# A change to a kernel

A Trainium2 kernel in Tile. Each change is traced through the code before it is run; then its result is given, and at the end why.

## The inputs

From the reference program:

~~~python
kernel_name = 'mk_adj_resnorm_d2_adj_128_08a8eb'
_drawn_inputs = setup_inputs
def setup_inputs(seed: int = 0):
    np.random.seed(seed)
    _w = jnp.asarray
    def _rec_inputs():
        import jax
        import jax.numpy as jnp
        _gk = jax.random.key(seed)
        x = -0.000929 + 1 * jax.random.normal(jax.random.fold_in(_gk, 1), (2708, 128), jnp.float32)
        _w = (1.0 + jnp.arange(2708, dtype=jnp.float32)) ** -0.5
        _w = _w / _w.mean()
        _pij = jnp.clip(0.00590842 * _w[:, None] * _w[None, :], 0.0, 1.0)
        _a = jax.random.uniform(jax.random.fold_in(_gk, 2), (2708, 2708)) < _pij
        _af = _a.astype(jnp.float32)
        adj = _af
        return x, adj
    x, adj = _rec_inputs()
    def _L0_gnn_setup():
        import jax, jax.numpy as jnp
        import numpy as np
        N, D = (8192, 128)
        EDGE_PROB = 0.005
        COS_EPS = 1e-08
        key = jax.random.key(seed)
        kx, ka = jax.random.split(key)
        x = jax.random.normal(kx, (N, D), dtype=jnp.float32)
        adj = (jax.random.uniform(ka, (N, N)) < EDGE_PROB).astype(jnp.float32)
        return {'t': jnp.float32(0.0), 'x': x, 'adj': adj, 'alpha': jnp.float32(0.5), 'beta': jnp.float32(1.0)}
    _L0_gnn_all = _L0_gnn_setup()
    _L0_gnn_in = {k: v for k, v in _L0_gnn_all.items() if k in ('t', 'alpha', 'beta', )}
    del _L0_gnn_all
    def _L1_gnn_setup():
        import jax, jax.numpy as jnp
        import numpy as np
        N_NODE = 4096
        N_FEA_IN = 128
        N_FEA_OUT = 128
        key = jax.random.key(seed)
        k_x, k_a, k_w, k_att = jax.random.split(key, 4)
        stdv_w = 1.0 / np.sqrt(N_FEA_OUT)
        stdv_a = 1.0 / np.sqrt(2 * N_FEA_OUT)
        X = jax.random.normal(k_x, (N_NODE, N_FEA_IN), dtype=jnp.float32)
        A = jax.random.uniform(k_a, (N_NODE, N_NODE), dtype=jnp.float32)
        W = jax.random.uniform(k_w, (N_FEA_IN, N_FEA_OUT), minval=-stdv_w, maxval=stdv_w, dtype=jnp.float32)
        a = jax.random.uniform(k_att, (1, 2 * N_FEA_OUT), minval=-stdv_a, maxval=stdv_a, dtype=jnp.float32)
        return {'X': X, 'A': A, 'W': W, 'a': a}
    _L1_gnn_all = _L1_gnn_setup()
    _L1_gnn_in = {k: v for k, v in _L1_gnn_all.items() if k in ('W', 'a', )}
    del _L1_gnn_all
    return {
        "x": x,
        "adj": adj,
        "L0_gnn_t": _L0_gnn_in["t"],
        "L0_gnn_alpha": _L0_gnn_in["alpha"],
        "L0_gnn_beta": _L0_gnn_in["beta"],
        "L1_gnn_W": _L1_gnn_in["W"],
        "L1_gnn_a": _L1_gnn_in["a"],
    }
def setup_inputs(seed=0):
    import zlib
    import numpy as np
    out = dict(_drawn_inputs(seed))
    spreads = {}
    factors = {}
    for name, (base, spread) in spreads.items():
        noise = np.random.default_rng([zlib.crc32(name.encode()), seed]).standard_normal(out[name].shape)
        drawn = base * np.exp(spread * noise) if base else spread * noise
        out[name] = jnp.asarray(drawn.astype(out[name].dtype))
    for name, factor in factors.items():
        out[name] = (out[name] * factor).astype(out[name].dtype)
    return out
~~~

## The kernel

This version passes the check below. Parts that the changes do not touch are left out, as marked.

~~~python
from contextlib import ExitStack
import concourse.bass as bass
import concourse.tile as tile
from concourse import mybir
from concourse.bass import ts
from concourse.masks import make_identity
from concourse._compat import with_exitstack
F32 = mybir.dt.float32
AF = mybir.ActivationFunctionType
ALU = mybir.AluOpType
AX = mybir.AxisListType
PSUM = bass.MemoryType.PSUM
P = 128
N = 2708
D = 128
NB = (N + P - 1) // P
NP = NB * P
LAST = N - (NB - 1) * P
SW = 512
NS = (N + SW - 1) // SW
LN_EPS = 1e-5
# ... lines 22 to 30 stand in the diff
KEPT = 3
LIMIT = 16.0
STEEP = 30.0
@with_exitstack
def grouped(
    ctx: ExitStack,
    tc: tile.TileContext,
    x: bass.AP,
    adj: bass.AP,
    adj_t: bass.AP,
    alpha: bass.AP,
    beta: bass.AP,
# ... lines 43 to 48 stand in the diff
    def pool(name, bufs=1, space=None, side="left", stack=ctx):
        kw = {"space": space} if space else {}
        return stack.enter_context(
            tc.tile_pool(name=name, bufs=bufs, side=side, reuse_waits="tile", **kw)
        )
    const = pool("const")
    small = pool("small", 4)
    def width(s):
        return min(SW, N - s * SW)
    def blocks(s):
        return min(SW // P, NB - s * (SW // P))
    def valid(ib):
        return LAST if ib == NB - 1 else P
    x_rows = x.rearrange("(b p) d -> p b d", p=P)
    late = pool("late", side="right")
    l0 = ExitStack()
    lps = ExitStack()
    lp = pool("lp", side="right", stack=lps)
    x_sb = lp.tile([P, NB, D], F32, name="x_sb")
    parts = ((0, 4), (4, NB))
    for b0, b1 in parts:
        nc.sync.dma_start(x_sb[:, b0:b1, :], x_rows[:, b0:b1, :])
    ident = const.tile([P, P], F32, name="ident")
    make_identity(nc, ident)
    ones = const.tile([P, P], F32, name="ones")
    nc.gpsimd.memset(ones, 1.0)
    eps = const.tile([P, 1], F32, name="eps")
    nc.gpsimd.memset(eps, LN_EPS)
    w_sb = const.tile([P, D], F32, name="w_sb")
    nc.scalar.dma_start(w_sb, w)
    a_sb = const.tile([P, 2], F32, name="a_sb")
    nc.scalar.dma_start(a_sb, a_t)
    beta_sb = const.tile([P, 1], F32, name="beta_sb")
    nc.scalar.dma_start(beta_sb, beta.to_broadcast([P, 1]))
# ... lines 83 to 85 left out
    nc.scalar.dma_start(sig, alpha.to_broadcast([P, 1]))
    nc.scalar.activation(sig, sig, AF.Exp, scale=-1.0)
    nc.vector.tensor_scalar(sig, sig, 1.0, None, ALU.add)
    nc.vector.reciprocal(sig, sig)
    wa_bc = const.tile([P, 2, P], F32, name="wa_bc")
    def counted(name, pattern, base, step, size):
        t = const.tile([P, size], F32, name=name)
# ... lines 93 to 97 left out
    col = counted("col", [[1, P]], 0, 0, P)
    bound_no = counted("bound_no", [[1, Q]], 1, 0, Q)
    node = counted("node", [[P, NB]], 0, 1, NB)
    pad = const.tile([P, NB], F32, name="pad")
    nc.vector.tensor_scalar(pad, node, N - 0.5, 1e6, ALU.is_gt, ALU.mult)
    from_n = const.tile([P, NB], F32, name="from_n")
    nc.vector.tensor_scalar(from_n, node, float(-N), None, ALU.add)
    after_node = const.tile([P, 2], F32, name="after_node")
    nc.vector.tensor_scalar(after_node, node[:, 0:2], 1.0, None, ALU.add)
    after = const.tile([P, P], F32, name="after")
    nc.gpsimd.affine_select(
        out=after, in_=ones, compare_op=ALU.is_gt, fill=0.0, base=0,
        pattern=[[1, P]], channel_multiplier=-1,
    )
    going = const.tile([P, NG, NB], F32, name="going")
    nc.gpsimd.memset(going, 1.0)
    nc.gpsimd.memset(going[:, :, 0], 0.0)
    row0, row1, rest, head = (
        const.tile([P, 1], F32, name=n) for n in ("row0", "row1", "rest", "head")
    )
    nc.vector.tensor_scalar(row0, node[:, 0:1], 0.0, None, ALU.is_equal)
# ... lines 119 to 126 stand in the diff
        at = small.tile([P, 1], F32, tag="at", name="at")
        nc.vector.tensor_scalar(
            at, node[:, 0:1], 32.0 * q + 1, 0.25, ALU.is_equal, ALU.mult
        )
        nc.vector.tensor_tensor(floor, floor, at, ALU.add)
    deg = const.tile([P, NB], F32, name="deg")
    dis = const.tile([P, NB], F32, name="dis")
    live = const.tile([P, NB], F32, name="live")
    cnt = const.tile([P, NS, 2, 2], F32, name="cnt")
    theta = const.tile([P, 2], F32, name="theta")
    ntheta = const.tile([P, 2], F32, name="ntheta")
    latest = {}
    def pinned(engine, op, *args, **kwargs):
        with ExitStack() as e:
            if engine in latest:
                e.enter_context(tc.issue_after(latest[engine].ins))
            latest[engine] = op(*args, **kwargs)
    strict = []
    def mm(op, *args, **kwargs):
        if strict:
# ... lines 147 to 152 stand in the diff
        return t.unsqueeze(1).to_broadcast([P, m, n])
    def to_rows(acc, v, nb, ps):
        t = lp.tile([P, SW], F32, tag="to_rows", name="tr_sb", bufs=2)
        if v < nb * P:
            nc.gpsimd.memset(t[:, v : nb * P], 0.0)
        nc.scalar.copy(t[:, :v], acc[:, :v])
        rows = ps.tile([P, SW // P, P], F32, tag="tp", name="tr_ps")
        for b in range(nb):
            mm(nc.tensor.transpose, rows[:, b, :], t[:, ts(b, P)], ident)
        return rows
    def layernorm_stats(h, nb):
# ... lines 164 to 178 stand in the diff
    strip_b = pool("strip_b", stack=l0)
    def load_strip(s, pl, pieces=2):
        v = width(s)
        t = pl.tile([P, NB, v if s == NS - 1 else SW], F32, tag="strip", name=f"strip{s}")
        src = adj_t[:, s * SW : s * SW + v].rearrange("(b p) i -> p b i", p=P)
        for k in range(pieces):
            h0, h1 = NB * k // pieces, NB * (k + 1) // pieces
            nc.sync.dma_start(t[:, h0:h1, :v], src[:, h0:h1, :])
        return t
    att = lp.tile([P, NB, D], F32, name="att")
    nc.vector.tensor_scalar(att, x_sb, sig, -1.0, ALU.mult, ALU.mult)
    order = (2, 3, 4, 5, 0, 1)
    strips = {}
    pss = ExitStack()
    ps_acc = pool("ps_acc", 2, PSUM, stack=pss)
    ps_tp = pool("ps_tp", 2, PSUM, stack=pss)
    with ExitStack() as es:
        pa = pool("pa", stack=es)
        pz = pool("pz", 4, stack=es)
        pn = pool("pn", 2, stack=es)
        ps_mm = pool("ps_mm", 4, PSUM, stack=es)
# ... lines 200 to 202 left out
        xn = pn.tile([P, NB, P], F32, tag="row", name="xn")
        xn_t = pa.tile([P, NP], F32, name="xn_t")
        ss = small.tile([P, NB], F32, tag="ss", name="ss", bufs=1)
        strips[order[0]] = load_strip(order[0], strip_a, 4)
        for b0, b1 in parts:
            xs, r = x_sb[:, b0:b1, :], ss[:, b0:b1]
            nc.vector.tensor_tensor(xn[:, b0:b1, :], xs, xs, ALU.mult)
            nc.vector.tensor_reduce(r, xn[:, b0:b1, :], AX.X, ALU.add)
# ... lines 211 to 216 left out
        for s in range(NS):
            nb = blocks(s)
            tp = ps_tp.tile([P, SW // P, P], F32, tag="tp", name="xn_ps")
# ... lines 220 to 231 left out
        def attended(s, acc, total):
            v, nb = width(s), blocks(s)
            sums = ps_tp.tile([P, SW // P, P], F32, tag="tp", name="sums")
# ... lines 235 to 241 left out
            rows = to_rows(acc, v, nb, ps_tp)
            for b in range(nb):
                ib = s * 4 + b
# ... lines 245 to 248 left out
        wt_ps = ps_mm.tile([P, SW], F32, tag="mm", name="wt_ps")
# ... lines 250 to 252 left out
        wa_ps = ps_mm.tile([P, SW], F32, tag="mm", name="wa_ps")
# ... lines 254 to 258 left out
        spread_ps = ps_mm.tile([P, SW], F32, tag="mm", name="spread_ps")
# ... lines 260 to 271 left out
        for b, far, op in ((0, -100.0, ALU.is_lt), (1, 100.0, ALU.is_gt)):
            edge = pa.tile([P, 1], F32, name=f"edge{b}")
            lim = 0.5 if b == 0 else Q - 1.5
# ... lines 275 to 281 left out
        for n, s in enumerate(order):
            v, nb = width(s), blocks(s)
            st = strips[s]
# ... lines 285 to 288 left out
            acc = ps_acc.tile([P, SW], F32, tag="acc", name="att_acc")
# ... lines 290 to 293 left out
            for jb in range(NB):
                sim = ps_mm.tile([P, SW], F32, tag="mm", name="sim")
# ... lines 296 to 310 left out
                nc.gpsimd.tensor_tensor(
                    total[:r, :v], total[:r, :v], p_t[:r, :v], ALU.add
# ... lines 313 to 318 left out
                if n == NS - 1 and jb == 11:
                    nc.vector.tensor_scalar(live, deg, 0.0, None, ALU.is_gt)
                    nc.vector.tensor_scalar(dis, deg, 1.0, None, ALU.max)
                    nc.scalar.activation(dis, dis, AF.Sqrt)
                    nc.vector.reciprocal(dis, dis)
                if n == NS - 1 and jb in (15, 18, 20, 21):
                    b0 = 0 if jb == 15 else scaled
                    scaled = jb + 1 if jb == NB - 1 else jb - 1
                    xs = x_sb[:, b0:scaled, :]
                    nc.vector.tensor_tensor(
                        xs, xs,
                        dis[:, b0:scaled].unsqueeze(2).to_broadcast([P, scaled - b0, D]),
                        ALU.mult,
                    )
            ended = (s, acc, total)
    es = ExitStack()
    strip_c = pool("strip_c", stack=l0)
    nat = pool("nat", 3, stack=l0)
    work2 = pool("work2", 2, stack=es)
    ps_tot = pool("ps_tot", 1, PSUM, side="right", stack=l0)
    ps_mm = pool("ps_mm2", 2, PSUM, stack=es)
    x1 = late.tile([P, NB, D], F32, name="x1")
    sc_p = late.tile([P, NB], F32, name="sc_p")
    sr_p = late.tile([P, NB], F32, name="sr_p")
    sr_b = late.tile([P, NP], F32, name="sr_b")
    low = late.tile([P, NB], F32, name="low")
# ... lines 345 to 351 stand in the diff
    early = KEPT * SW // 4
    def total_early(kb):
        a = nat.tile([P, KEPT * SW], F32, tag="nat", name="nat")
        nc.gpsimd.dma_start(a, adj_t[ts(kb, P), : KEPT * SW])
        for q in range(4):
            mm(
                nc.tensor.matmul, tot[32 * q : 32 * q + 32, 0, :early], e2_w[:, kb, :],
                a[:, q * early : (q + 1) * early],
                start=(kb == 0), stop=(kb == NB - 1),
                tile_position=(0, 32 * q), skip_group_check=True,
            )
    def total_kept(kb):
        for q in range(NS - KEPT):
            s = KEPT + q
            mm(
                nc.tensor.matmul, tot[32 * q : 32 * q + 32, 1, : width(s)], e2_w[:, kb, :],
                strips[s][:, kb, : width(s)],
                start=(kb == 0), stop=(kb == NB - 1),
                tile_position=(0, 32 * q), skip_group_check=True,
            )
# ... lines 372 to 379 stand in the diff
    others = [(total_early, kb) for kb in range(10, NB)]
    def fill(pattern):
# ... lines 382 to 387 stand in the diff
    for s in range(NS):
        v, nb = width(s), blocks(s)
        if 2 <= s + 1 < NS - 1:
            strips[s + 1] = load_strip(s + 1, homes[s + 1])
        st = strips[s]
        acc = ps_acc.tile([P, SW], F32, tag="acc", name="dif_acc")
        for jb in range(NB):
            nc.tensor.matmul(
                acc[:, :v],
                x_sb[:, jb, :],
                st[:, jb, :v],
                start=(jb == 0),
                stop=(jb == NB - 1),
            )
        if s == 0:
            attended(*ended)
        if s == NS - 1:
            strict.append(s)
        rows = to_rows(acc, v, nb, ps_tp)
# ... lines 407 to 414 stand in the diff
        for b in range(nb):
            ib = s * 4 + b
            normalized(x1[:, ib, :], h, mv, rstd, b, valid(ib))
        wide = nb * P
        if strict:
            fill("ekkk")
        tp = ps_tp.tile([P, SW // P, P], F32, tag="tp", name="x1_ps")
# ... lines 422 to 429 stand in the diff
        for k, lim, op in ((1, ntheta, ALU.is_ge), (0, theta, ALU.is_le)):
            pb = ps_mm.tile([P, SW], F32, tag="mm", name="sb_ps")
            mm(
                nc.tensor.matmul, pb[:, :wide], wa_bc[:, k, :], x1_t[:, :wide],
                start=True, stop=True,
# ... lines 435 to 456 stand in the diff
                nc.tensor.matmul, pn[:, b, :], x1_t[:, ts(b, P)], w_sb,
# ... lines 458 to 464 stand in the diff
        )
# ... lines 466 to 472 stand in the diff
    l1 = ExitStack()
    tab = pool("tab", side="right", stack=l1)
    sort = ExitStack()
    tmp = pool("tmp", side="right", stack=sort)
# ... lines 477 to 538 stand in the diff
        dve(
            "tensor_tensor_scan",
            run.rearrange("p g b -> p (g b)"), going.rearrange("p g b -> p (g b)"),
            hot.rearrange("p g b -> p (g b)"), 0.0, ALU.mult, ALU.add,
        )
        of = tab.tile([P, NG], F32, name=name + "_of")
        dve("tensor_copy", of, run[:, :, NB - 1])
        ahead = ps_x.tile([P, SW], F32, tag="ahead", name="ahead", bufs=2)
# ... lines 547 to 624 stand in the diff
    def gather_xw(g):
        nc.gpsimd.indirect_dma_start(
            out=xws[:, g, :],
            out_offset=None,
            in_=xw_d[:, :],
            in_offset=bass.IndirectOffsetOnAxis(ap=j_no[:, g : g + 1], axis=0),
# ... lines 631 to 646 stand in the diff
    tails = flow.tile([P, NG, N - TAIL], F32, name="tails")
    ps_num = pool("ps_num", 3, PSUM, stack=l1)
# ... lines 649 to 676 stand in the diff
    logs, nums = {}, {}
    def log_of(g, i0, i1):
        return tails[:, g, :] if i0 == TAIL else logs[g][:, i0:i1]
    def multiply(g, s, i0, i1):
        num = nums[g, s] = ps_num.tile([P, SW], F32, tag="num", name="num")
        mm(
            nc.tensor.matmul, num[:, : i1 - i0], wt[:, g, :], ring[g % RING][:, i0:i1],
            start=True, stop=True,
        )
    def carry(g, s, i0, i1):
        if g + 1 < NG:
            dve(
                "tensor_copy", ring[(g + 1) % RING][:2, i0:i1], nums[g, s][:2, : i1 - i0]
            )
    def log(g, s, i0, i1):
        num = nums.pop((g, s))
        pinned(
            "ACT", nc.scalar.activation, log_of(g, i0, i1), num[:, : i1 - i0], AF.Ln,
            bias=head, scale=rest,
        )
    def divide(g, i0, i1):
        t = log_of(g, i0, i1)
        dve(
            "scalar_tensor_tensor", t, sr_b[:, i0:i1], nc_s[:, g : g + 1], t,
            ALU.max, ALU.subtract,
        )
        pinned("ACT", nc.scalar.activation, t, t, AF.Exp, bias=c_s[:, g : g + 1])
    def weigh(g, s, i0, i1):
        mm(
            nc.tensor.matmul, accs[s][:, : i1 - i0], xws[:, g, :], log_of(g, i0, i1),
            start=(g == 0), stop=(g == NG - 1),
        )
    ready = []
    def some(n):
        for _ in range(min(n, len(ready))):
# ... lines 712 to 719 stand in the diff
            logs[g] = flow.tile([P, TAIL], F32, tag="q", name="q", bufs=4)
        for k, item in enumerate(work[n]):
            if n == 0 or k > 2:
# ... lines 723 to 741 stand in the diff
        for g in pair:
            divide(g, 0, half)
            divide(g, half, TAIL)
            divide(g, TAIL, N)
        for item in ahead:
            carry(*item)
        ready = [item for item in work[n] if item[1] < NS - 1]
# ... lines 749 to 758 stand in the diff
    mt = turn.tile([P, NB * P], F32, tag="t", name="mt")
    nc.gpsimd.memset(mt[:, N:], 0.0)
    for s, i0, i1 in strips_m:
        eng = nc.vector.tensor_copy if s % 2 else nc.scalar.copy
        eng(mt[:, i0:i1], accs[s][:, : i1 - i0])
    def rows_of(t, b0, n):
        rows = ps_num.tile([P, SW // P, P], F32, tag="num", name="rows")
        for b in range(n):
            nc.tensor.transpose(rows[:, b, :], t[:, ts(b, P)], ident)
        return rows
    for b0 in range(0, NB, 4):
        n = min(4, NB - b0)
        rows = rows_of(mt[:, b0 * P :], b0, n)
        nc.vector.tensor_tensor(
            m_sb[:, b0 : b0 + n, :], rows[:, :n, :], over(back[:, b0 : b0 + n], n, D), ALU.mult
        )
    lens = tab.tile([P, 2 * NG], F32, name="lens")
    nc.vector.tensor_copy(lens[:, :NG], k_of)
    nc.vector.tensor_copy(lens[:, NG:], j_of)
    lens_ps = ps_num.tile([P, SW], F32, tag="num", name="lens_ps")
    nc.tensor.matmul(lens_ps[:, : 2 * NG], ones, lens, start=True, stop=True)
    no = tab.tile([P, 4], F32, name="no")
    nc.vector.tensor_reduce(no[:, 0:1], lens_ps[:, : 2 * NG], AX.X, ALU.max)
    nc.vector.tensor_scalar(no[:, 0:1], no[:, 0:1], G + 0.5, None, ALU.is_gt)
    nc.vector.tensor_reduce(no[:, 1:2], lens_ps[:, NG : 2 * NG], AX.X, ALU.add)
    nc.vector.tensor_scalar(no[:, 1:2], no[:, 1:2], float(N), None, ALU.not_equal)
    wild = tab.tile([P, 3], F32, name="wild")
    for k, src in enumerate((sr_p, sc_p)):
        nc.vector.tensor_reduce(
            wild[:, k : k + 1], src, AX.X, ALU.max, apply_absolute_value=True
        )
    nc.vector.tensor_scalar(wild[:, 2:3], beta_sb, LIMIT / STEEP, None, ALU.mult)
# ... lines 791 to 795 left out
    no_ps = ps_num.tile([P, SW], F32, tag="num", name="no_ps")
# ... lines 797 to 805 left out
    for p0, p1 in PARTS:
# ... lines 807 to 824 left out
        nb = (w_ + P - 1) // P
        ib = p0 // P
# ... lines 827 to 829 left out
        for acc, (h0, h1) in zip(hacc, hs):
            nc.scalar.copy(ht[:, h0:h1], acc[:, : h1 - h0])
        hh = hp.tile([P, 8, D], F32, tag="hh", name="hh")
        for b0 in range(0, nb, 4):
            n = min(4, nb - b0)
            rows = rows_of(ht[:, b0 * P :], b0, n)
# ... lines 836 to 838 left out
        mv, rstd = layernorm_stats(hh, nb)
# ... lines 840 to 861 left out
):
    nc = tc.nc
    const = ctx.enter_context(tc.tile_pool(name="const", bufs=1))
    work = ctx.enter_context(tc.tile_pool(name="work", bufs=2))
    small = ctx.enter_context(tc.tile_pool(name="small", bufs=4))
    strip_a = ctx.enter_context(tc.tile_pool(name="strip_a", bufs=1))
    ps_mm = ctx.enter_context(tc.tile_pool(name="ps_mm", bufs=3, space=PSUM))
    ps_acc = ctx.enter_context(tc.tile_pool(name="ps_acc", bufs=2, space=PSUM))
    ps_tp = ctx.enter_context(tc.tile_pool(name="ps_tp", bufs=3, space=PSUM))
    def width(s):
        return min(SW, N - s * SW)
# ... lines 873 to 876 left out
    ident = const.tile([P, P], F32, name="ident")
# ... lines 878 to 888 left out
    nc.scalar.activation(sig, sig, AF.Exp, scale=-1.0)
# ... lines 890 to 893 left out
    att = const.tile([P, NB, D], F32, tag="att_den", name="att", bufs=2)
    deg = const.tile([P, NB], F32, name="deg")
    dis = const.tile([P, NB], F32, name="dis")
# ... lines 897 to 918 left out
        rows = ps_tp.tile([P, SW // P, P], F32, tag="tp", name="tr_ps")
# ... lines 920 to 923 left out
        mv = small.tile([P, SW // P, 2], F32, tag="mv", name="mv")
        for b in range(nb):
            st = small.tile([P, 6], F32, tag="st", name="st")
            nc.vector.bn_stats(st, h[:, b, :])
            nc.vector.bn_aggr(mv[:, b, :], st)
        rstd = small.tile([P, SW // P], F32, tag="rstd", name="rstd")
# ... lines 930 to 934 left out
    with tc.tile_pool(name="pa", bufs=1) as pa, tc.tile_pool(
        name="pz", bufs=3
    ) as pz, tc.tile_pool(name="pt", bufs=2) as pt:
# ... lines 938 to 950 left out
            tp = ps_tp.tile([P, SW // P, P], F32, tag="tp", name="xn_ps")
# ... lines 952 to 970 left out
                    sim = ps_mm.tile([P, SW], F32, tag="mm", name="sim")
# ... lines 972 to 989 left out
                    tp = ps_tp.tile([P, SW // P, P], F32, tag="tp", name="p_ps")
# ... lines 991 to 999 left out
            acc = ps_acc.tile([P, SW], F32, tag="acc", name="att_acc")
# ... lines 1001 to 1027 left out
    late = ctx.enter_context(tc.tile_pool(name="late", bufs=1))
    work2 = ctx.enter_context(tc.tile_pool(name="work2", bufs=2))
    x1 = late.tile([P, NB, D], F32, name="x1")
    xw = late.tile([P, NB, D], F32, name="xw")
    sc_p = late.tile([P, NB], F32, name="sc_p")
    sr_p = late.tile([P, NB], F32, name="sr_p")
# ... lines 1034 to 1039 left out
    for s in range(NS):
        v, nb = width(s), blocks(s)
        st = strip(s)
        acc = ps_acc.tile([P, SW], F32, tag="acc", name="dif_acc")
# ... lines 1044 to 1051 left out
        rows = to_rows(acc, v, nb)
# ... lines 1053 to 1059 left out
        mv, rstd = layernorm_stats(h, nb)
# ... lines 1061 to 1067 left out
        wide = nb * P
        tp = ps_tp.tile([P, SW // P, P], F32, tag="tp", name="x1_ps")
        for b in range(nb):
            nc.tensor.transpose(tp[:, b, :], x1[:, s * 4 + b, :], ident)
        x1_t = work2.tile([P, SW], F32, tag="x1_t", name="x1_t")
# ... lines 1073 to 1075 left out
        pw = ps_mm.tile([P, SW], F32, tag="mm", name="xwt_ps")
# ... lines 1077 to 1079 left out
        pn = ps_mm.tile([P, SW // P, D], F32, tag="mm", name="xw_ps")
# ... lines 1081 to 1085 left out
        pp = ps_mm.tile([P, SW // P, 2], F32, tag="mm", name="s_ps")
# ... lines 1087 to 1090 left out
        for k, dst in ((0, sc_p), (1, sr_p)):
            for b in range(nb):
                ib = s * 4 + b
                r = valid(ib)
                nc.vector.tensor_copy(dst[:r, ib : ib + 1], pp[:r, b, k : k + 1])
        for k, dst in ((0, sc_b), (1, sr_b)):
            pb = ps_mm.tile([P, SW], F32, tag="mm", name="sb_ps")
# ... lines 1098 to 1136 left out
    def weigh(s, jb, r):
        v, nb = width(s), blocks(s)
        if jb == 0:
            accs[s] = ps_acc.tile([P, SW], F32, tag="acc", name="m_acc")
        nc.tensor.matmul(
            accs[s][:, :v], xw[:, jb, :], r, start=(jb == 0), stop=(jb == NB - 1)
        )
        if jb == NB - 1:
            rows = to_rows(accs.pop(s), v, nb)
            nc.vector.tensor_copy(m_sb[:, s * 4 : s * 4 + nb, :], rows[:, :nb, :])
    den = den_columns(0)
    waiting = None
    for n, (s, jb) in enumerate(units):
        st = strip(s)
# ... lines 1151 to 1153 left out
        num = ps_mm.tile([P, SW], F32, tag="mm", name="num")
# ... lines 1155 to 1164 left out
        if waiting is not None:
            weigh(*waiting)
        waiting = (s, jb, ratio(num, s, jb))
    weigh(*waiting)
    for s in range(NS):
        v, nb = width(s), blocks(s)
        st = strip(s)
        acc = ps_acc.tile([P, SW], F32, tag="acc", name="h_acc")
# ... lines 1173 to 1180 left out
        rows = to_rows(acc, v, nb)
# ... lines 1182 to 1185 left out
        mv, rstd = layernorm_stats(h, nb)
        for b in range(nb):
            nc.vector.tensor_scalar(
                h[:, b, :], h[:, b, :], mv[:, b, 0:1], rstd[:, b : b + 1],
                ALU.subtract, ALU.mult,
# ... lines 1191 to 1197 left out
        if v > full * P:
            nc.scalar.dma_start(out[s * SW + full * P : N, :], h[: v - full * P, full, :])
def kernel(x, adj, L0_gnn_t, L0_gnn_alpha, L0_gnn_beta, L1_gnn_W, L1_gnn_a):
# ... lines 1201 to 1203 left out
    def padded(a):
        a = np.asarray(a)
        return np.concatenate([a, np.zeros((NP - N, a.shape[1]), a.dtype)], axis=0)
    arrays = {
        "in_x": padded(x),
        "in_adj": padded(adj),
        "in_adj_t": padded(np.asarray(adj).T),
        "in_alpha": np.asarray(L0_gnn_alpha).reshape(1, 1),
        "in_beta": np.asarray(L0_gnn_beta).reshape(1, 1),
        "in_w": np.ascontiguousarray(L1_gnn_W),
        "in_a_t": np.ascontiguousarray(np.asarray(L1_gnn_a).reshape(2, D).T),
    }
    nc = bacc.Bacc("TRN2", target_bir_lowering=False, num_devices=1)
    args = [
        nc.dram_tensor(n, a.shape, mybir.dt.from_np(a.dtype), kind="ExternalInput").ap()
# ... lines 1219 to 1227 stand in the diff
    return r.results[0]["out_0"]
~~~

## The check

Each version is built for the chip and then run in the instruction-level simulator with its race detector on. The run must end, and the outputs must be finite and agree with the reference within bounds. A version can fail by a data race, a semaphore race, a deadlock, NaN or inf, wrong values, a read of memory that it has not written, or a refusal by the build. The simulator fills memory that was never written with NaN and refuses most reads of bytes that still belong to an earlier tile. Tile gives a tile its slot at its first write; tiles of one tag take their slots in the order in which the code first writes them, while other ready work may be reordered; a deadlock over slots is found when the kernel is built.

## Change 1, to the kernel above

~~~diff
--- before.py
+++ after.py
@@ -22,9 +22,8 @@
 LEAK = 0.01
 FAR = -1e30
 G = 126
-NG = 25
+NG = 24
 Q = 256
-BASE = 4096
 RING = 5
 TAIL = (NS - 1) * SW
 PARTS = ((0, 1024), (1024, 2048), (2048, TAIL), (TAIL, N))
@@ -43,6 +42,7 @@
     w: bass.AP,
     a_t: bass.AP,
     xw_d: bass.AP,
+    g_d: bass.AP,
     out: bass.AP,
 ):
     nc = tc.nc
@@ -119,8 +119,8 @@
     nc.vector.tensor_scalar(row1, node[:, 0:1], 1.0, None, ALU.is_equal)
     nc.vector.tensor_scalar(rest, node[:, 0:1], 1.5, None, ALU.is_gt)
     nc.vector.tensor_scalar(head, node[:, 0:1], 1.5, None, ALU.is_lt)
-    no_row = const.tile([P, 1], F32, name="no_row")
-    nc.vector.tensor_scalar(no_row, head, float(BASE), float(N), ALU.mult, ALU.add)
+    four = const.tile([P, 32], F32, name="four")
+    nc.vector.tensor_reduce(four, ident.rearrange("p (q g) -> p g q", q=4), AX.X, ALU.add)
     floor = const.tile([P, 1], F32, name="floor")
     nc.vector.tensor_scalar(floor, node[:, 0:1], 1.0, 0.25, ALU.is_equal, ALU.mult)
     for q in range(1, 4):
@@ -147,6 +147,11 @@
             pinned("PE", op, *args, **kwargs)
         else:
             op(*args, **kwargs)
+    def dve(op, *args, **kwargs):
+        if strict:
+            pinned("DVE", getattr(nc.vector, op), *args, **kwargs)
+        else:
+            getattr(nc.vector, op)(*args, **kwargs)
     def over(t, m, n):
         return t.unsqueeze(2).to_broadcast([P, m, n])
     def along(t, m, n):
@@ -164,15 +169,15 @@
         mv = small.tile([P, 8, 2], F32, tag="mv", name="mv")
         for b in range(nb):
             st = small.tile([P, 6], F32, tag="st", name="st")
-            nc.vector.bn_stats(st, h[:, b, :])
-            nc.vector.bn_aggr(mv[:, b, :], st)
+            dve("bn_stats", st, h[:, b, :])
+            dve("bn_aggr", mv[:, b, :], st)
         rstd = small.tile([P, 8], F32, tag="rstd", name="rstd")
         nc.scalar.activation(rstd[:, :nb], mv[:, :nb, 1], AF.Sqrt, bias=eps)
-        nc.vector.reciprocal(rstd[:, :nb], rstd[:, :nb])
+        dve("reciprocal", rstd[:, :nb], rstd[:, :nb])
         return mv, rstd
     def normalized(dst, h, mv, rstd, b, r=P):
-        nc.vector.tensor_scalar(
-            dst[:r], h[:r, b, :], mv[:r, b, 0:1], rstd[:r, b : b + 1],
+        dve(
+            "tensor_scalar", dst[:r], h[:r, b, :], mv[:r, b, 0:1], rstd[:r, b : b + 1],
             ALU.subtract, ALU.mult,
         )
     strip_a = pool("strip_a", stack=l0)
@@ -345,7 +350,6 @@
     e2_p = late.tile([P, NB], F32, name="e2_p")
     e2_w = late.tile([P, NB, 32], F32, name="e2_w")
     ct = late.tile([P, 4], F32, name="ct")
-    diag = late.tile([P, 4, P], F32, name="diag")
     nc.gpsimd.memset(e2_w, 0.0)
     nc.gpsimd.memset(x1[:, NB - 1, :], 0.0)
     tot = ps_tot.tile([P, 2, SW], F32, name="tot")
@@ -372,8 +376,8 @@
     def tally(s, src, lim, op, k):
         for h in range(2):
             junk = work2.tile([P, SW], F32, tag="junk", name="junk")
-            nc.vector.tensor_scalar(
-                junk[:, : width(s)], src[:, : width(s)], lim[:, h : h + 1], 0.0, op,
+            dve(
+                "tensor_scalar", junk[:, : width(s)], src[:, : width(s)], lim[:, h : h + 1], 0.0, op,
                 ALU.add, accum_out=cnt[:, s, k, h : h + 1],
             )
     kept = [(total_kept, kb) for kb in range(NB)]
@@ -382,6 +386,30 @@
         for c in pattern:
             f, kb = (kept if c == "k" else others).pop(0)
             f(kb)
+    nxt_b = late.tile([P, Q], F32, name="nxt_b")
+    def spread_out(t, n):
+        ps = ps_acc.tile([P, SW], F32, tag="acc", name="spread_ps")
+        for c in range(n):
+            mm(
+                nc.tensor.matmul, ps[:, ts(c, P)], t[:, c : c + 1].to_broadcast([P, P]),
+                ident, start=True, stop=True,
+            )
+        return ps
+    def reached(ct_ps):
+        nxt = small.tile([P, 2], F32, tag="nxt", name="nxt")
+        for h in range(2):
+            more = work2.tile([P, SW], F32, tag="junk", name="more")[:, :Q]
+            dve("tensor_scalar", more, ct_ps[:, :Q], ct[:, h : h + 1], None, ALU.subtract)
+            dve(
+                "scalar_tensor_tensor", more, ct_ps[:, Q:], ct[:, 2 + h : 3 + h], more,
+                ALU.subtract, ALU.max,
+            )
+            fits = work2.tile([P, SW], F32, tag="junk", name="fits")[:, :Q]
+            dve(
+                "tensor_scalar", fits, more, G + 0.5, 0.0, ALU.is_lt, ALU.add,
+                accum_out=nxt[:, h : h + 1],
+            )
+        return nxt
     strips = {0: strips[0], 1: strips[1]}
     homes = {2: strip_a, 3: strip_b, 4: strip_a, 5: strip_c}
     strips[5] = load_strip(5, strip_c, 1)
@@ -407,8 +435,8 @@
         h = work2.tile([P, SW // P, D], F32, tag="h", name="h")
         for b in range(nb):
             ib = s * 4 + b
-            nc.vector.scalar_tensor_tensor(
-                h[:, b, :], rows[:, b, :], dis[:, ib : ib + 1], att[:, ib, :],
+            dve(
+                "scalar_tensor_tensor", h[:, b, :], rows[:, b, :], dis[:, ib : ib + 1], att[:, ib, :],
                 ALU.mult, ALU.add,
             )
         mv, rstd = layernorm_stats(h, nb)
@@ -422,8 +450,8 @@
         for b in range(nb):
             mm(nc.tensor.transpose, tp[:, b, :], x1[:, s * 4 + b, :], ident)
         x1_t = work2.tile([P, SW], F32, tag="x1_t", name="x1_t")
-        nc.vector.tensor_copy(
-            x1_t[:, :wide], tp[:, :nb, :].rearrange("p b i -> p (b i)")
+        dve(
+            "tensor_copy", x1_t[:, :wide], tp[:, :nb, :].rearrange("p b i -> p (b i)")
         )
         cols = slice(s * SW, s * SW + wide)
         pbs = []
@@ -435,22 +463,27 @@
             )
             tally(s, pb, lim, op, k)
             pbs.append(pb)
-        if s == NS - 1:
-            nc.vector.tensor_reduce(ct, cnt.rearrange("p s k h -> p (k h) s"), AX.X, ALU.add)
-            nc.vector.tensor_tensor(diag, along(ident, 4, P), over(ct, 4, P), ALU.mult)
+        if strict:
+            dve("tensor_reduce", ct, cnt.rearrange("p s k h -> p (k h) s"), AX.X, ALU.add)
+            fill("k")
+            ct_ps = spread_out(ct, 4)
+            fill("k")
         nc.scalar.activation(sr_b[:, cols], pbs[0][:, :wide], AF.Copy, scale=1.0 - LEAK)
         for pb, dst in zip(pbs, (sr_p, sc_p)):
             for b in range(nb):
                 ib = s * 4 + b
                 junk = work2.tile([P, P], F32, tag="picked", name="picked", bufs=2)
-                nc.vector.scalar_tensor_tensor(
-                    junk, pb[:, ts(b, P)], 1.0, ident, ALU.mult, ALU.mult,
-                    accum_out=dst[:, ib : ib + 1],
+                dve(
+                    "scalar_tensor_tensor", junk, pb[:, ts(b, P)], 1.0, ident, ALU.mult,
+                    ALU.mult, accum_out=dst[:, ib : ib + 1],
                 )
         mine = slice(s * 4, s * 4 + nb)
-        nc.vector.tensor_scalar(low[:, mine], sr_p[:, mine], LIMIT, -LIMIT, ALU.min, ALU.max)
+        dve("tensor_scalar", low[:, mine], sr_p[:, mine], LIMIT, -LIMIT, ALU.min, ALU.max)
         nc.scalar.activation(e2_p[:, mine], low[:, mine], AF.Exp, scale=LEAK)
         nc.gpsimd.tensor_copy(e2_w[:, mine, 1], e2_p[:, mine])
+        if strict:
+            nxt = reached(ct_ps)
+            nxt_ps = spread_out(nxt, 2)
         pn = ps_mm.tile([P, SW // P, D], F32, tag="mm", name="xw_ps")
         for b in range(nb):
             mm(
@@ -458,7 +491,11 @@
                 start=True, stop=True,
             )
         xw = work2.tile([P, SW // P, D], F32, tag="xw", name="xw")
-        nc.vector.tensor_copy(xw[:, :nb, :], pn[:, :nb, :])
+        if strict:
+            nc.scalar.copy(xw[:, :nb, :], pn[:, :nb, :])
+            dve("tensor_copy", nxt_b, nxt_ps[:, :Q])
+        else:
+            nc.vector.tensor_copy(xw[:, :nb, :], pn[:, :nb, :])
         nc.scalar.dma_start(
             xw_d[s * SW : s * SW + wide, :].rearrange("(b p) d -> p b d", p=P),
             xw[:, :nb, :],
@@ -466,7 +503,7 @@
         if s in (3, 4):
             for kb in range(5 * s - 15, 5 * s - 10):
                 total_early(kb)
-    fill("ek")
+    fill("kekkekkekkekkk")
     es.close()
     pss.close()
     lps.close()
@@ -477,62 +514,44 @@
     ps_x = pool("ps_x", 2, PSUM, stack=sort)
     e1_p = tab.tile([P, NB], F32, name="e1_p")
     nc.scalar.activation(e1_p, low, AF.Exp)
-    ct_ps = ps_x.tile([P, SW], F32, tag="x", name="ct_ps")
-    mm(
-        nc.tensor.matmul, ct_ps, ones, diag.rearrange("p a b -> p (a b)"),
-        start=True, stop=True,
-    )
-    fill("kekk")
-    nxt = tmp.tile([P, 2], F32, name="nxt")
-    for h in range(2):
-        more = tmp.tile([P, Q], F32, tag="more", name="more")
-        nc.vector.tensor_scalar(
-            more, ct_ps[:, :Q], ct[:, h : h + 1], None, ALU.subtract
-        )
-        nc.vector.scalar_tensor_tensor(
-            more, ct_ps[:, Q:], ct[:, 2 + h : 3 + h], more, ALU.subtract, ALU.max
-        )
-        fits = tmp.tile([P, Q], F32, tag="fits", name="fits")
-        nc.vector.tensor_scalar(
-            fits, more, G + 0.5, 0.0, ALU.is_lt, ALU.add, accum_out=nxt[:, h : h + 1]
-        )
-    diag2 = tmp.tile([P, 2, P], F32, name="diag2")
-    nc.vector.tensor_tensor(diag2, along(ident, 2, P), over(nxt, 2, P), ALU.mult)
-    nxt_ps = ps_x.tile([P, SW], F32, tag="x", name="nxt_ps")
-    mm(
-        nc.tensor.matmul, nxt_ps[:, :Q], ones, diag2.rearrange("p a b -> p (a b)"),
-        start=True, stop=True,
-    )
-    fill("kkekkekkekkekk")
-    nxt_b = tmp.tile([P, Q], F32, name="nxt_b")
-    nc.vector.tensor_copy(nxt_b, nxt_ps[:, :Q])
+    vk = tmp.tile([P, NB], F32, name="vk")
+    dve("scalar_tensor_tensor", vk, sr_p, -1.0, pad, ALU.mult, ALU.add)
+    vj = tmp.tile([P, NB], F32, name="vj")
+    dve("tensor_tensor", vj, sc_p, pad, ALU.add)
+    back = tab.tile([P, NB], F32, name="back")
+    dve("tensor_tensor", back, live, e2_p, ALU.mult)
+    ons = {"k": (3, None), "j": (2, None)}
+    for name, (m, _) in ons.items():
+        t = tmp.tile([P, m, NB, 32], F32, name=name + "_ons")
+        nc.gpsimd.memset(t[:, :, :, NG:], 0.0)
+        ons[name] = t
     ends = tmp.tile([P, NG], F32, name="ends")
-    nc.vector.tensor_copy(ends[:, 0:1], nxt_b[:, 0:1])
+    dve("tensor_copy", ends[:, 0:1], nxt_b[:, 0:1])
     for g in range(1, NG):
         junk = tmp.tile([P, Q], F32, tag="more", name="junk")
-        nc.vector.scalar_tensor_tensor(
-            junk, bound_no, ends[:, g - 1 : g], nxt_b, ALU.is_equal, ALU.mult,
-            accum_out=ends[:, g : g + 1],
+        dve(
+            "scalar_tensor_tensor", junk, bound_no, ends[:, g - 1 : g], nxt_b,
+            ALU.is_equal, ALU.mult, accum_out=ends[:, g : g + 1],
         )
     thr_ps = ps_x.tile([P, SW], F32, tag="x", name="thr_ps")
     for h in range(2):
         hit = tmp.tile([P, NG], F32, tag=f"hit{h}", name="hit")
-        nc.vector.tensor_scalar(
-            hit, ends, after_node[:, h : h + 1], theta[:, h : h + 1],
+        dve(
+            "tensor_scalar", hit, ends, after_node[:, h : h + 1], theta[:, h : h + 1],
             ALU.is_equal, ALU.mult,
         )
         mm(
             nc.tensor.matmul, thr_ps[:, :NG], ones, hit, start=(h == 0), stop=(h == 1)
         )
-    fill("kekk")
+    fill("kkk")
     thr = tmp.tile([P, NG + 1], F32, name="thr")
     nc.gpsimd.memset(thr[:, 0:1], -1e9)
-    nc.vector.tensor_copy(thr[:, 1:], thr_ps[:, :NG])
-    def dve(op, *args, **kwargs):
-        pinned("DVE", getattr(nc.vector, op), *args, **kwargs)
-    def grouped_by(name, v):
-        gt = tmp.tile([P, NG + 1, NB], F32, tag="gt", name="gt")
+    dve("tensor_copy", thr[:, 1:], thr_ps[:, :NG])
+    def beyond(name, v):
+        gt = tmp.tile([P, NG + 1, NB], F32, name=name + "_gt")
         dve("tensor_tensor", gt, along(v, NG + 1, NB), over(thr, NG + 1, NB), ALU.is_gt)
+        return gt
+    def grouped_by(name, gt):
         hot = tmp.tile([P, NG, NB], F32, name=name + "_hot")
         dve("tensor_tensor", hot, gt[:, :NG, :], gt[:, 1:, :], ALU.subtract)
         run = tmp.tile([P, NG, NB], F32, name=name + "_run")
@@ -547,78 +566,80 @@
         mm(nc.tensor.matmul, ahead[:, :NG], after, of, start=True, stop=True)
         return hot, run, ahead, of
     def placed(name, hot, run, ahead):
+        dve(
+            "tensor_tensor", ons[name][:, 0, :, :NG], hot.rearrange("p g b -> p b g"),
+            over(from_n, NB, NG), ALU.mult,
+        )
         dve("tensor_tensor", run, run, over(ahead[:, :NG], NG, NB), ALU.add)
         dve("tensor_tensor", run, run, hot, ALU.mult)
         at = tmp.tile([P, NB], F32, name=name + "_at")
         dve("tensor_reduce", at, run.rearrange("p g b -> p b g"), AX.X, ALU.add)
         dve("tensor_scalar", at, at, 1.0, None, ALU.add)
-        onp = tmp.tile([P, NB, P], F32, name=name + "_onp")
-        dve("tensor_tensor", onp, over(at, NB, P), along(col, NB, P), ALU.is_equal)
-        return onp
-    def by_group(name, hot, values):
-        ons = tmp.tile([P, len(values), NG, NB], F32, name=name + "_ons")
-        for k, val in enumerate(values):
-            dve("tensor_tensor", ons[:, k, :, :], hot, along(val, NG, NB), ALU.mult)
-        return ons
-    def table(onp, ons, m):
-        ps = ps_x.tile([P, SW], F32, tag="x", name="tab_ps")
-        o = ps[:, : m * NG].rearrange("p (m n) -> p m n", n=NG)
+        halves = []
+        for b0, b1 in ((0, 12), (12, NB)):
+            onp = tmp.tile([P, b1 - b0, P], F32, tag=f"onp{b0}", name=f"{name}_onp{b0}")
+            dve(
+                "tensor_tensor", onp, over(at[:, b0:b1], b1 - b0, P),
+                along(col, b1 - b0, P), ALU.is_equal,
+            )
+            halves += [onp[:, b, :] for b in range(b1 - b0)]
+        return halves
+    def valued(name, k, hot, val):
         for b in range(NB):
+            nc.scalar.activation(
+                ons[name][:, k, b, :NG], hot[:, :, b], AF.Identity, scale=val[:, b : b + 1]
+            )
+    tables = {
+        name: (
+            ps_x.tile([P, SW], F32, tag="x", name=name + "_tps"),
+            tmp.tile([P, 3, P], F32, name=name + "_t"),
+            ps_x.tile([P, SW], F32, tag="sel", name=name + "_sel", bufs=2),
+        )
+        for name in "kj"
+    }
+    def table(name, onp, v0, v1, p0=0):
+        ps, t, sel = tables[name]
+        for v in range(v0, v1):
+            for b in range(NB):
+                q = b % 4
+                mm(
+                    nc.tensor.matmul, ps[32 * q : 32 * q + 32, ts(v, P)],
+                    ons[name][:, v, b, :], onp[b], start=(b < 4), stop=(b + 4 >= NB),
+                    tile_position=(0, 32 * q), skip_group_check=True,
+                )
+        nc.scalar.copy(
+            t[:, v0:v1, :].rearrange("p v n -> p (v n)"), ps[:, v0 * P : v1 * P]
+        )
+        for v in range(v0, v1):
             mm(
-                nc.tensor.matmul, o, onp[:, b, :], ons[:, :, :, b],
-                start=(b == 0), stop=(b == NB - 1),
-            )
-        return o
-    def rows_of_table(name, o, m, none):
-        got = tab.tile([P, m, NG], F32, name=name)
-        dve("tensor_copy", got, o)
+                nc.tensor.matmul, sel[: P - p0, ts(v, NG)], t[:, v, p0:], four[:, :NG],
+                start=True, stop=True,
+            )
+        return sel[:, : 3 * NG].rearrange("p (v n) -> p v n", n=NG)
+    def rows_of_table(name, o, n):
         idx = tab.tile([P, NG], mybir.dt.uint32, name=name + "_no")
-        dve("tensor_scalar", idx, got[:, 0, :], none, None, ALU.add)
-        return got, idx
-    vk = tmp.tile([P, NB], F32, name="vk")
-    nc.vector.scalar_tensor_tensor(vk, sr_p, -1.0, pad, ALU.mult, ALU.add)
-    vj = tmp.tile([P, NB], F32, name="vj")
-    nc.vector.tensor_tensor(vj, sc_p, pad, ALU.add)
-    k_hot, k_run, k_ahead, k_of = grouped_by("k", vk)
-    fill("ekk")
-    j_hot, j_run, j_ahead, j_of = grouped_by("j", vj)
-    k_ons = by_group("k", k_hot, [from_n, e1_p, e2_p])
+        dve("tensor_scalar", idx[:n], o[:n, 0, :], float(N), None, ALU.add)
+        return idx
+    k_gt = beyond("k", vk)
+    k_hot, k_run, k_ahead, k_of = grouped_by("k", k_gt)
+    valued("k", 1, k_hot, e1_p)
+    valued("k", 2, k_hot, e2_p)
+    fill("ekkekkee")
+    j_gt = beyond("j", vj)
     k_onp = placed("k", k_hot, k_run, k_ahead)
+    k_tab = table("k", k_onp, 0, 1, P - G)
+    j_hot, j_run, j_ahead, j_of = grouped_by("j", j_gt)
+    k_no = rows_of_table("k", k_tab, G)
+    valued("j", 1, j_hot, sc_p)
+    table("k", k_onp, 1, 3)
     fill("eee")
-    k_tab = table(k_onp, k_ons, 3)
-    j_ons = by_group("j", j_hot, [from_n, sc_p])
-    j_onp = placed("j", j_hot, j_run, j_ahead)
-    j_tab = table(j_onp, j_ons, 2)
-    kt, k_no = rows_of_table("kt", k_tab, 3, no_row)
-    e1_s, e2_s = kt[:, 1, :], kt[:, 2, :]
-    dve("tensor_scalar", e1_s, e1_s, row0, None, ALU.add)
-    dve("tensor_scalar", e2_s, e2_s, row1, None, ALU.subtract)
-    assert not kept and not others
-    back = tab.tile([P, NB], F32, name="back")
-    nc.vector.tensor_tensor(back, live, e2_p, ALU.mult)
-    l0.close()
-    main = ExitStack()
-    ring_p = pool("ring", stack=l1)
-    ring = [ring_p.tile([P, N], F32, name=f"ring{k}") for k in range(RING)]
-    xws = ring_p.tile([P, NG, D], F32, name="xws")
-    for q in range(4):
-        dve(
-            "tensor_scalar", ring[0][:2, q * early : (q + 1) * early],
-            tot[32 * q : 32 * q + 2, 0, :early], floor[32 * q : 32 * q + 2], None, ALU.max,
-        )
-    for q in range(NS - KEPT):
-        s = KEPT + q
-        dve(
-            "tensor_scalar", ring[0][:2, s * SW : s * SW + width(s)],
-            tot[32 * q : 32 * q + 2, 1, : width(s)], floor[32 * q : 32 * q + 2], None,
-            ALU.max,
-        )
+    assert not kept and not others, (len(kept), len(others))
     def gather(g):
         nc.gpsimd.indirect_dma_start(
-            out=ring[g % RING],
+            out=ring[g % RING][P - G :, :],
             out_offset=None,
             in_=adj_t[:, :],
-            in_offset=bass.IndirectOffsetOnAxis(ap=k_no[:, g : g + 1], axis=0),
+            in_offset=bass.IndirectOffsetOnAxis(ap=k_no[:G, g : g + 1], axis=0),
             bounds_check=NP - 1,
             oob_is_err=False,
         )
@@ -631,16 +652,53 @@
             bounds_check=NP - 1,
             oob_is_err=False,
         )
-    for g in (*range(1, RING - 1), 0):
+    j_onp = placed("j", j_hot, j_run, j_ahead)
+    carried = tmp.tile([P, 2, SW], F32, name="carried")
+    for r0, r1, k, c in ((0, P, 0, early), (0, 64, 1, SW), (64, 96, 1, width(NS - 1))):
+        dve(
+            "tensor_scalar", carried[r0:r1, k, :c], tot[r0:r1, k, :c], floor[r0:r1], None,
+            ALU.max,
+        )
+    l0.close()
+    main = ExitStack()
+    ring_p = pool("ring", stack=l1)
+    xws = ring_p.tile([P, NG, D], F32, name="xws")
+    ring = [ring_p.tile([P, N], F32, name=f"ring{k}") for k in range(RING)]
+    for q in range(4):
+        nc.sync.dma_start(
+            ring[0][:2, q * early : (q + 1) * early],
+            carried[32 * q : 32 * q + 2, 0, :early],
+        )
+    for q in range(NS - KEPT):
+        s = KEPT + q
+        nc.sync.dma_start(
+            ring[0][:2, s * SW : s * SW + width(s)],
+            carried[32 * q : 32 * q + 2, 1, : width(s)],
+        )
+    for g in range(RING):
         gather(g)
-    jt, j_no = rows_of_table("jt", j_tab, 2, float(N))
+    kt = tab.tile([P, 2, NG], F32, name="kt")
+    dve("tensor_scalar", kt[:, 0, :], k_tab[:, 1, :], row0, None, ALU.add)
+    dve("tensor_scalar", kt[:, 1, :], k_tab[:, 2, :], row1, None, ALU.subtract)
+    e1_s, e2_s = kt[:, 0, :], kt[:, 1, :]
+    j_tab = table("j", j_onp, 0, 2)
     c_s = tab.tile([P, NG], F32, name="c_s")
-    dve("tensor_scalar", c_s, jt[:, 1, :], LIMIT, -LIMIT, ALU.min, ALU.max)
+    dve("tensor_scalar", c_s, j_tab[:, 1, :], LIMIT, -LIMIT, ALU.min, ALU.max)
     dve("tensor_scalar", c_s, c_s, 1.0 - LEAK, None, ALU.mult)
     g_s = tab.tile([P, NG], F32, name="g_s")
     nc.scalar.activation(g_s, c_s, AF.Exp)
+    j_no = rows_of_table("j", j_tab, P)
     nc_s = tab.tile([P, NG], F32, name="nc_s")
     dve("tensor_scalar", nc_s, c_s, -1.0, None, ALU.mult)
+    g_ps = ps_x.tile([P, SW], F32, tag="ahead", name="g_ps", bufs=2)
+    mm(
+        nc.tensor.matmul, g_ps[:NG, :P], four[:, :NG], tables["j"][1][:, 1, :],
+        start=True, stop=True,
+    )
+    g_r = tmp.tile([P, P], F32, name="g_r")
+    dve("tensor_scalar", g_r[:NG], g_ps[:NG, :P], LIMIT, -LIMIT, ALU.min, ALU.max)
+    nc.scalar.activation(g_r[:NG], g_r[:NG], AF.Exp, scale=1.0 - LEAK)
+    nc.scalar.dma_start(g_d, g_r[:NG, 2:])
     sort.close()
     flow = pool("flow", stack=main)
     m_p = pool("m_p", side="right", stack=l1)
@@ -649,28 +707,29 @@
     ps_m = pool("ps_m", 5, PSUM, stack=l1)
     m_sb = m_p.tile([P, NB, D], F32, name="m_sb")
     wt = m_p.tile([P, NG, P], F32, name="wt")
+    g_b = m_p.tile([P, NG, G], F32, name="g_b")
+    def weights(gs, g0, src):
+        for g in gs:
+            dve(
+                "tensor_scalar", wt[:, g, 2:], src[:, g - g0, :], e1_s[:, g : g + 1],
+                e2_s[:, g : g + 1], ALU.mult, ALU.subtract,
+            )
+        rows = wt[:, gs[0] : gs[-1] + 1, 2:]
+        dve("tensor_scalar", rows, rows, 0.0, None, ALU.max)
+    gb_ps = ps_num.tile([P, SW], F32, tag="num", name="gb")
+    gb = gb_ps[:, : 4 * G].rearrange("p (a b) -> p a b", b=G)
+    for g in range(4):
+        mm(
+            nc.tensor.matmul, gb[:, g, :], g_s[:, g : g + 1].to_broadcast([P, P]),
+            ident[:, 2:], start=True, stop=True,
+        )
     dve("tensor_copy", wt[:, :, 0], e1_s)
     dve("tensor_scalar", wt[:, :, 1], e2_s, -1.0, None, ALU.mult)
-    def weights(g0):
-        n = min(4, NG - g0)
-        dg = flow.tile([P, 4, G], F32, tag="dg", name="dg")
-        dve(
-            "tensor_tensor", dg[:, :n, :], along(ident[:, 2:], n, G),
-            over(g_s[:, g0 : g0 + n], n, G), ALU.mult,
-        )
-        gb_ps = ps_num.tile([P, SW], F32, tag="num", name="gb")
-        gb = gb_ps[:, : n * G].rearrange("p (a b) -> p a b", b=G)
-        mm(
-            nc.tensor.matmul, gb_ps[:, : n * G], ones,
-            dg[:, :n, :].rearrange("p a b -> p (a b)"), start=True, stop=True,
-        )
-        for g in range(g0, g0 + n):
-            dve(
-                "tensor_scalar", wt[:, g, 2:], gb[:, g - g0, :], e1_s[:, g : g + 1],
-                e2_s[:, g : g + 1], ALU.mult, ALU.subtract,
-            )
-        rows = wt[:, g0 : g0 + n, 2:]
-        dve("tensor_scalar", rows, rows, 0.0, None, ALU.max)
+    weights(range(1), 0, gb)
+    weights(range(1, 4), 0, gb)
+    nc.scalar.dma_start(
+        g_b[:, 4:, :], g_d[4:, :].unsqueeze(0).to_broadcast([P, NG - 4, G])
+    )
     strips_m = [(s, s * SW, s * SW + width(s)) for s in range(NS)]
     accs = [ps_m.tile([P, SW], F32, tag="m", name="m_acc") for _ in range(NS - 1)]
     half = 3 * SW
@@ -712,8 +771,7 @@
             weigh(*ready.pop(0))
     gather_xw(0)
     gather_xw(1)
-    weights(0)
-    pairs = [range(g, min(NG, g + 2)) for g in range(0, NG, 2)]
+    pairs = [range(1)] + [range(g, min(NG, g + 2)) for g in range(1, NG, 2)]
     work = [[(g, *m) for g in pair for m in strips_m] for pair in pairs]
     for n, pair in enumerate(pairs):
         for g in pair:
@@ -723,19 +781,16 @@
                 multiply(*item)
                 carry(*item)
             log(*item)
-            if k == 5:
-                if n % 2 == 0 and 2 * n + 4 < NG:
-                    weights(2 * n + 4)
-                else:
-                    some(1)
-            if k == 9:
+            if k in (5, 9):
                 some(1)
             if item[1] == NS - 1:
-                if item[0] + RING - 1 < NG:
-                    gather(item[0] + RING - 1)
+                if item[0] + RING < NG:
+                    gather(item[0] + RING)
                 if item[0] + 2 < NG:
                     gather_xw(item[0] + 2)
         ahead = work[n + 1][:3] if n + 1 < len(work) else []
+        if ahead and pairs[n + 1][-1] > 3:
+            weights(pairs[n + 1], 0, g_b)
         for item in ahead:
             multiply(*item)
         some(len(ready))
@@ -749,10 +804,9 @@
         if ahead:
             some(4)
     accs.append(ps_num.tile([P, SW], F32, tag="num", name="m_tail"))
-    for g in range(NG - 1):
+    some(len(ready))
+    for g in range(NG):
         weigh(g, *strips_m[-1])
-    some(len(ready))
-    weigh(NG - 1, *strips_m[-1])
     strict.clear()
     main.close()
     turn = pool("turn", stack=l1)
@@ -1219,9 +1273,10 @@
         for n, a in arrays.items()
     ]
     xw_d = nc.dram_tensor("xw_d", (NP, D), F32, kind="Internal").ap()
+    g_d = nc.dram_tensor("g_d", (NG, G), F32, kind="Internal").ap()
     out = nc.dram_tensor("out_0", (N, D), F32, kind="ExternalOutput").ap()
     with tile.TileContext(nc) as tc:
-        bad = grouped(tc, *args, xw_d, out)
+        bad = grouped(tc, *args, xw_d, g_d, out)
         with tc.If(bad > 0):
             general(tc, *args, out)
     r = run_bass_kernel_spmd(nc, [arrays], core_ids=[0])
~~~

### Trace

1. Hunks in order.
 - Constants: `NG` 25 to 24; `BASE` goes.
 - Signature: new DRAM buffer `g_d` (24, 126).
 - Const pool: `four` [128,32] replaces `no_row`.
 - `dve` moves up and pins only while `strict`; layernorm, `tally` and the strip loop use it.
 - Late pool: `diag` goes, `nxt_b` comes; `spread_out` (tag "acc") and `reached` (tags "nxt", "junk") are new.
 - Last strip: `ct_ps` and `nxt_ps` are now made there; the fill strings change.
 - Sort phase: 32-wide `ons`, quadrant-accumulated tables, new tag "sel" with 2 banks, `onp` in two halves.
 - Ring: `gather` fills rows 2 to 127; rows 0 and 1 come by DMA from `carried`; prefetch depth is 5.
 - Weights: `g_b` [128,24,126] is loaded from `g_d`; `weights(gs, g0, src)` is new; `pairs` starts with a single group.
 - Tail: the order of `weigh` changes; the host declares `g_d`.

2. Fill counts, since an empty list would make `pop(0)` fail. `kept` has 22 items and `others` has kb 10 to 21, which is 12. The e's: 1 ("ekkk"), 4 ("kekkekkekkekkk"), 4 ("ekkekkee"), 3 ("eee"), total 12. The k's: 3, 1, 1, 10, 3 ("kkk"), 4, total 22. The assert holds.

3. `spread_out`: lhsT is column c of `t` broadcast to 128 columns and rhs is `ident`, so out[m,n] = t[n,c], which is what ones times a diagonal gave. Each matmul is a complete group, so a later `start` in the bank loses no open sum. With "acc" at 2 slots, `ct_ps` takes the strip-4 slot and `nxt_ps` the strip-5 slot, freed by the copy in `to_rows`. The DVE order (picks, `reached`, copy of `nxt_b`) and the PE order (`ct_ps`, fill, `nxt_ps`, `pn`) form no cycle.

4. PSUM in the sort phase: tag x 2, ahead 2, sel 2 and `tot` 2 banks make 8, after `es` and `pss` closed. Tag x goes to `thr_ps`, k table, j table; the third waits for the copy into `thr`, issued earlier. The third "ahead" tile, `g_ps`, waits for k's `placed`, also earlier.

5. Tables: `start=(b < 4), stop=(b + 4 >= NB)` with q = b % 4. Quadrant 0 takes b = 0, 4, ..., 20; quadrant 3 takes 3, ..., 19. Each quadrant opens once per v and closes before the next v starts. The Trainium skill's PSUM page states that a starting matmul clears bits per bank and written quadrant, so the four interleaved groups do not disturb each other. Columns 24 to 31 of `ons` are zeroed by `memset(t[:, :, :, NG:], 0.0)`, and columns 0 to 23 come from `placed` and `valued`. `four[p,g]` is 1 where p % 32 == g, so its matmul sums the quadrants.

6. Are unwritten rows of k's `sel` read? The first call writes rows 0 to 125 of columns 0 to 23, and `rows_of_table("k", k_tab, G)` reads exactly `[:n]` = 126. Columns 24 to 71 are written on all rows by the second call before `kt` reads them. Only `k_no[:G]` goes to the gather. Closed there.

7. Are the `onp` halves, one buffer per tag, overwritten too early? `table("k", k_onp, 1, 3)` precedes `placed("j", ...)` in the code, so j's first write waits on earlier instructions only.

8. Ring 0: 4 × 384 columns cover 0 to 1535, then 512, 512 and 148 cover up to 2708 on rows 0 and 1. `carried` reads `tot` on (0-127, 384), (0-63, 512) and (64-95, 148), all written by the early and kept matmuls. Empty slots give index 2708, a padded row inside `bounds_check=NP - 1`. Rings 1 to 4 get rows 0 and 1 from `carry`. `gather(item[0] + RING)` follows all six multiplies of its group in program order, so its write after read is tracked.

9. SBUF: `g_b` adds 24 × 126 × 4 = 12096 bytes to `m_p`. In the main phase ring about 66.4 KB, flow 55.2 KB, `m_p` 35.6 KB, late about 27 KB and constants about 10 KB come to some 195 KB, well below the usable 208 KiB. `tmp` falls from about 49 to 48 KB. No refusal follows.

10. `g_d`: `g_r` has 24 rows; `g_r[:NG, 2:]` is 24 × 126 and equals exp of the clamped, scaled value, as `g_s` does. The read back is `g_b[:, 4:, :]` from `g_d[4:, :]`, 20 groups. Only groups 4 to 23 of `g_b` are thereby written; no other printed line writes `g_b`.

11. Which groups of `g_b` are read? `pairs = [range(1)] + [range(g, min(NG, g + 2)) for g in range(1, NG, 2)]` gives {0}, {1,2}, {3,4}, {5,6}, ..., {23}. The guard is `if ahead and pairs[n + 1][-1] > 3: weights(pairs[n + 1], 0, g_b)`.
 - n = 0: next pair {1,2}, last 2, skipped.
 - n = 1: next pair {3,4}, last 4 > 3, so `weights(range(3, 5), 0, g_b)` runs.
 - Inside, `for g in gs` starts with g = 3 and reads `src[:, g - g0, :]` = `g_b[:, 3, :]`.
 - Middle and last trips, {11,12} and {23}, read written groups.

12. Does something else supply group 3? `weights(range(1, 4), 0, gb)` already wrote `wt[:, 3, 2:]` from PSUM, into `wt` rather than `g_b`. The call at n = 1 then overwrites it from bytes 1512 to 2015 of `g_b`, which nobody wrote. `g_b` sits in `m_p`, opened on the right after `sort.close()`; it lies 23552 bytes into the pool, inside the span `tmp` held just before. Those bytes therefore belong to earlier sort tiles or were never filled. The read happens on every schedule, before `multiply` of group 3.

13. The tail: `some(len(ready))` drains strips 0 to 4, then groups 0 to 23 are weighed for the last strip in order, so start and stop fall right.

14. Ranking: the only fault found is the read of `g_b[:, 3, :]`, certain on every path through the grouped code, which always runs before the `If`. If the simulator let the bytes through as NaN, NaN would follow in `wt`; the unwritten or stale read comes first. The forecast is a refusal of that read.

Verdict before the run: it reads memory that it has not written, or goes out of bounds (chance of passing: 4 in 100).

### Result

The version read memory that it had not written, or went out of bounds.

~~~text
RuntimeError: Attempt to read data for sbuf tensor g_b_2764 (id: 593) accessed memory that's potentially conflicting with
  - j_onp12_2640 (line 580, id: 576)
~~~

## Trying a fix

Steps 11 and 12 found this: `g_b_2764` (id 593) is read at group 3, whose bytes still belong to `j_onp12_2640` (id 576, line 580). The call needs to start at group 4; widening the load would only recompute the finished `wt[:, 3, 2:]`.

~~~diff
--- before.py
+++ after.py
@@ -791,5 +791,5 @@
         ahead = work[n + 1][:3] if n + 1 < len(work) else []
         if ahead and pairs[n + 1][-1] > 3:
-            weights(pairs[n + 1], 0, g_b)
+            weights(range(max(4, pairs[n + 1][0]), pairs[n + 1][-1] + 1), 0, g_b)
         for item in ahead:
             multiply(*item)
~~~

The pair {3, 4} now gives range(4, 5), and every later pair stays whole, so only groups 4 to 23 of `g_b` are read, all of them loaded. Group 3 keeps the weights made from `gb`. The guard keeps each range non-empty, and no space is added. The remaining risk is a second fault that the stopped run hid, such as in the later pairs or the reordered tail; a pass is likelier. Chance of passing: 82 in 100.

The patched version passed the check.

The run bears the cause out, since the patch changes only the range of groups passed to this call. Nothing of the change is given up and no order is added. The pass covers the whole version in the simulator, not each hunk alone, and the patched version was not run on a chip. The call did not have to start at group 4: by the code, loading `g_b[:, 3:, :]` from `g_d[3:, :]` would also mend the read, and would make group 3's weights a second time (not run).

## Why change 1 failed

The rule comes from the message and the check's description: the simulator refuses most reads of a tile's bytes while they still hold another tile's data, this one included. Before the change there was no `g_b`; the old `weights(g0)` built each group's factors in PSUM by a matmul just before reading them, so no group could be missing.

A chip would be harmed: by the code, `wt[:, 3, 2:]` would be overwritten with values made from leftover bytes of the sort phase instead of the group's exponentials (not run).

The trace in hindsight. Step 11 decided it, by running the loop until n = 1 and listing the members of the pair; step 10 supplied the written range, groups 4 to 23, and step 12 the pool that held the bytes before; the message names the tile. Step 10 gives `g_r` 24 rows: the tile has 128, of which 24 are written and sent to `g_d`. Recounted and found to hold: 12 e's and 22 k's in the fills, 23552 bytes before `g_b`, 1512 to 2015 for group 3 and 12096 bytes in all. The patched version's pass settles the doubts on space, the fill counts, the quadrant tables and the PSUM slots as far as the build and simulator go.

To carry over. When a buffer is filled only from some index on and its readers come in groups, test each member of the group that straddles the boundary, not only the last; a guard on the first member alone would here skip group 4, whose weights come only from `g_b`.
